# A change to a kernel

A Trainium2 kernel in raw Bass. Each change is traced through the code before it is run; then its result is given, and at the end why.

## The inputs

From the reference program:

~~~python
kernel_name = 'mk_adj_resnorm_d1_adj_r2_4501f5'
~~~

The reference program's inputs, by name, type and shape:

~~~text
x: float32 [8192, 128]
adj: float32 [8192, 8192]
L0_gnn_Wq: float32 [128, 128]
L0_gnn_bq: float32 [128]
L0_gnn_Wk: float32 [128, 128]
L0_gnn_bk: float32 [128]
L0_gnn_Wv: float32 [128, 128]
L0_gnn_bv: float32 [128]
L0_gnn_Ws: float32 [128, 128]
L0_gnn_bs: float32 [128]
L0_gnn_Wb: float32 [384, 1]
~~~

## The kernel

This version passes the check below. Parts that the changes do not touch are left out, as marked.

~~~python
import concourse.bass as bass
from concourse import mybir
from contextlib import ExitStack
F32 = mybir.dt.float32
BF16 = mybir.dt.bfloat16
U32 = mybir.dt.uint32
I32 = mybir.dt.int32
ALU = mybir.AluOpType
ACT = mybir.ActivationFunctionType
AX = mybir.AxisListType.X
P = 128
N = 8192
D = 128
H, C = 4, 32
T = N // P
SCALE = float(C) ** -0.5
EPS = 1e-5
MASKED = -1e30
FLOOR = -1e29
TINY = 1e-30
GROUP = 4
GROUPS = T // GROUP
PARTS = 4
PART = N // PARTS
ADJ_RING = PARTS + 1
SLABS = 16
WORD = N // SLABS
SLABS_A_PART = SLABS // PARTS
LEVELS = 3
CODE = 512
BASE = 127 * CODE
USED = -4.0e7
FIRST_PACKS = [4, 6, 9, 10]
FIRST_WORDS = 11
WINDOWS = [[2, 3], [4, 5, 6, 7]] + [list(range(t, t + 8)) for t in range(8, T, 8)]
WINDOW = 8
SCAN_FROM = WINDOWS[1][0]
LISTED = [0, 74, 61, 57, 49, 42, 40, 38, 34, 35, 34, 28, 33, 30, 28, 28, 28, 27, 26, 23, 23, 23, 24, 22, 22, 24, 23, 21,
          23, 21, 21, 19, 21, 21, 19, 17, 20, 21, 21, 18, 20, 19, 17, 22, 18, 19, 19, 17, 19, 16, 19, 22, 21, 17, 16, 21,
          19, 17, 17, 17, 17, 14, 16, 17]
STEP = 16
SLOTS_AT = {
# ... lines 43 to 51 left out
    26: (14, 14, 14, 14, 14, 13, 13, 13), 27: (13, 13, 13, 13, 13, 12, 12, 12), 28: (12, 12, 12, 12, 11, 11, 11, 11),
    29: (11, 11, 11, 11, 10, 10, 10, 10), 30: (10, 10, 9, 9, 9, 9, 9, 8), 31: (8, 8, 8, 7, 7, 7, 6, 5),
    32: (21, 19, 17, 17, 16, 16, 15, 15), 33: (14, 14, 14, 14, 14, 13, 13, 13), 34: (13, 13, 13, 12, 12, 12, 12, 12),
    35: (12, 12, 11, 11, 11, 11, 11, 11), 36: (11, 11, 10, 10, 10, 10, 10, 10), 37: (10, 10, 9, 9, 9, 9, 9, 9),
    38: (9, 8, 8, 8, 8, 8, 8, 8), 39: (7, 7, 7, 7, 6, 6, 5, 4), 40: (22, 17, 16, 15, 15, 14, 14, 14),
    41: (14, 13, 13, 13, 13, 12, 12, 12), 42: (12, 12, 11, 11, 11, 11, 11, 11), 43: (11, 11, 10, 10, 10, 10, 10, 10),
    44: (9, 9, 9, 9, 9, 9, 9, 9), 45: (8, 8, 8, 8, 8, 8, 8, 8), 46: (7, 7, 7, 7, 7, 7, 7, 6),
    47: (6, 6, 6, 6, 5, 5, 4, 3), 48: (22, 16, 15, 14, 14, 13, 13, 13), 49: (12, 12, 12, 12, 11, 11, 11, 11),
    50: (11, 11, 10, 10, 10, 10, 10, 10), 51: (10, 10, 9, 9, 9, 9, 9, 9), 52: (9, 9, 9, 8, 8, 8, 8, 8),
    53: (8, 8, 8, 7, 7, 7, 7, 7), 54: (7, 7, 7, 6, 6, 6, 6, 6), 55: (6, 5, 5, 5, 5, 4, 4, 4),
    56: (19, 15, 14, 13, 13, 12, 12, 12), 57: (12, 11, 11, 11, 11, 11, 10, 10), 58: (10, 10, 10, 10, 10, 9, 9, 9),
    59: (9, 9, 9, 9, 9, 9, 8, 8), 60: (8, 8, 8, 8, 8, 8, 7, 7), 61: (7, 7, 7, 7, 7, 7, 7, 6),
    62: (6, 6, 6, 6, 6, 6, 6, 5), 63: (5, 5, 5, 4, 4, 4, 3, 3)}
SLOTS = [SLOTS_AT[t][0] for t in range(T)]
TOP = 80
LANES = 96
MAX_S = 24
KV_SLOTS = 60
FLIGHT = 12
O_RING = 3
RECS = 10
STAGES = 7
REC = 212
LIST_AT = D
NODE_AT = D + TOP
DEGREE_MAX = 1023
GATHER_US = 1.3
SCAN_US = 15.0
LEAD = 4
BEHIND = 6
def chunks(p):
    n = -(-SLOTS[p] // MAX_S)
    return [SLOTS[p] // n + (c < SLOTS[p] % n) for c in range(n)]
def n_chunks(p):
    return len(chunks(p))
UNITS = [(p, c) for p in range(1, T) for c in range(n_chunks(p))]
UNIT_OF = {pc: k for k, pc in enumerate(UNITS)}
SIZES = [chunks(p)[c] for p, c in UNITS]
FOLD = 16
FOLDS = P // FOLD
FOLDED = {p: min(FOLDS, SLOTS_AT[p][0] - SLOTS_AT[p][1]) for p in (2, 4, 8, 16, 24, 40, 48)}
FOLD_AT = D + TOP + 1
FOLD_UNITS = {UNIT_OF[p, n_chunks(p) - 1]: i for i, p in enumerate(FOLDED)}
def folds(k):
    return FOLDED[UNITS[k][0]] if k in FOLD_UNITS else 0
def plain(k):
    return SIZES[k] - folds(k)
HELD = [plain(k) + (k in FOLD_UNITS) for k in range(len(UNITS))]
WINDOW_OF = {t: w for w, tiles in enumerate(WINDOWS) for t in tiles}
def half(k):
    return (HELD[k] + 1) // 2
def ring_plan():
    starts, free, pos = [], [], 0
    last = [0] * KV_SLOTS
    for k, s in enumerate(HELD):
        if pos + s > KV_SLOTS:
            pos = 0
        at_least = max(2 * (k + 1 - FLIGHT), 0)
        needs = [max([at_least] + last[pos:pos + i + 1]) for i in range(s)]
        for i in range(s):
            last[pos + i] = 2 * k + (1 if i < half(k) else 2)
        starts.append(pos)
        free.append(needs)
        pos += s
    return starts, free
START, FREE = ring_plan()
def scan_plan():
    at, t, credit = {}, WINDOWS[1][0], 0.0
    for k, (p, c) in enumerate(UNITS):
        credit = min(credit + GATHER_US * (HELD[k] + (2 if c == 0 else 0)) / SCAN_US, 1.5)
        if credit >= 1 and t < T:
            at[k], t, credit = t, t + 1, credit - 1
    return at
SCAN_AT = scan_plan()
LISTED_AT = {t: k for k, t in SCAN_AT.items()}
def list_rounds(t):
    return LISTED[t] // 8 + 1
def batch_plan():
    batches = [[1]]
    for tiles in WINDOWS:
        batches.append([tiles[0]])
        for t in tiles[1:]:
            last = batches[-1]
            if t < SCAN_FROM or list_rounds(t) != list_rounds(last[0]) or 8 * list_rounds(t) * (len(last) + 1) > LANES:
                batches.append([t])
            else:
                last.append(t)
    return batches
BATCHES = batch_plan()
BATCH_OF = {t: b for b in BATCHES for t in b}
def sort_plan():
    at = {}
    for b in BATCHES:
        if b[0] >= SCAN_FROM:
            for j, t in enumerate(b):
                at.setdefault(LISTED_AT[b[-1]] + j // 2, []).append(t)
    return at
SORT_AT = sort_plan()
KEYS_AT = {LISTED_AT[tiles[-1]]: w for w, tiles in enumerate(WINDOWS) if w > 0}
RANK_AT = {k + 1: w for k, w in KEYS_AT.items()}
PLACE_AT = {k + 2: w for k, w in KEYS_AT.items()}
def scatter_plan():
    at = {UNIT_OF[2, 0] - 1: 0}
    for k, w in KEYS_AT.items():
        last = UNIT_OF[WINDOWS[w][0], 0] - 1
        if w + 2 < len(WINDOWS):
            last = min(last, LISTED_AT[WINDOWS[w + 2][0]] - 1)
        at[min(k + 6, last)] = w
    return at
SCATTER_AT = scatter_plan()
def load_plan():
    at = {}
    scattered = {w: k for k, w in SCATTER_AT.items()}
    for p in range(WINDOWS[1][0], T):
        k = max(scattered[WINDOW_OF[p]], UNIT_OF[max(p - LEAD, 1), 0])
        at.setdefault(k, []).append(p)
    return at
LOAD_AT = load_plan()
DKEYS = 1024
DCHUNKS = N // DKEYS
LKEYS = 256
PEN = -2.0e27
FIRST_PIECE = 2
def piece_plan():
    begin, k = {}, FIRST_PIECE
    for c in range(DCHUNKS):
        for h in [None] + list(range(H)):
            while k in RANK_AT or k - 1 in RANK_AT:
                k += 1
            begin[k] = (c, h)
            k += 1
    return begin
PIECE_AT = piece_plan()
JOIN_AT = max(PIECE_AT) + 2
OVER_AT = max(PLACE_AT) + 1
LOOP_AT = OVER_AT + 2
STEPPED = [p for p in range(2, T) if UNIT_OF[p, 0] <= OVER_AT]
def rows_with(p, s):
    return STEP * sum(n > s for n in SLOTS_AT[p]) if p in STEPPED else P
def steps_down(p):
    return [(STEP * (g + 1), SLOTS[p] - n) for g, n in enumerate(SLOTS_AT[p])][::-1]
def head_no(c, h):
    return H * c + h
def heads_begun(k):
    return sum(h is not None for u, (c, h) in PIECE_AT.items() if u < k)
def windows_ranked(k):
    return 1 + sum(u <= k for u in RANK_AT)
def multi_upto(p):
    return sum(n_chunks(v) > 1 for v in range(1, p + 1))
def first_slot(p, c):
    return sum(chunks(p)[:c])
def slots_landed(k):
    return 16 * sum(s for j, s in enumerate(HELD[:k + 1]) if j % FLIGHT == k % FLIGHT)
def stores_of(b):
    return 16 * sum(g % STAGES == b for g in range(GROUPS))
def part_no(t, h):
    return PARTS * (t - 1) + h
def list_width(t):
    return max(LISTED[u] for u in WINDOWS[WINDOW_OF[t]]) if t > 1 else LISTED[1]
def rec_loads(p):
    return 16 * sum(1 + FOLDS * (u in FOLDED) for u in range(1, p + 1) if u % RECS == p % RECS)
def gnn_resnorm_kernel(nc, x, adj, Wq, bq, Wk, bk, Wv, bv, Ws, bs, Wb, x_cols, out):
    outer = ExitStack()
    with outer:
        kv_dram = nc.dram_tensor("kv_rows", (1 + N, 2 * D), F32, kind="Internal").ap()
        rec_dram = nc.dram_tensor("node_records", (N, REC), F32, kind="Internal").ap()
        late_dram = nc.dram_tensor("late_rows", (N, D), F32, kind="Internal").ap()
        def keep(name, shape, dt):
            return outer.enter_context(nc.sbuf_tensor(name, shape, dt))
        ident = keep("ident", [P, P], F32)
        gate_w = keep("gate_w", [P, 2 * D], F32)
# ... lines 223 to 233 left out
def sparse_tiles(nc, x, adj, Wq, bq, Wk, bk, Wv, bv, Ws, bs, Wb, kv_dram, x_cols, rec_dram, late_dram, ident, gate_w, eps_col, tile_list,
                 n_dense, n_late, w_all, b_row, bk_col, bq_col, ones, out):
    ctx = ExitStack()
    with ctx:
        def sb(name, shape, dt):
            return ctx.enter_context(nc.sbuf_tensor("s_" + name, shape, dt))
        def bank(name, width=512):
            return ctx.enter_context(nc.psum_tensor("s_" + name, [P, width], F32))
        def sem(name):
            return ctx.enter_context(nc.semaphore("s_" + name))
# ... lines 244 to 389 left out
        bits_ready = sem("bits_ready")
        first_listed = sem("first_listed")
        kv_summed = sem("kv_summed")
        kv_ready = sem("kv_ready")
        pad_stored = sem("pad_stored")
        kv_stored = [sem(f"kv_stored{i}") for i in range(STAGES)]
        adj_loaded = [sem(f"adj_loaded{i}") for i in range(ADJ_RING)]
        masked = sem("masked")
        part_packed = sem("part_packed")
        words_taken = sem("words_taken")
        words_checked = sem("words_checked")
        diag_ready = sem("diag_ready")
        keys_spread = sem("keys_spread")
        ranked = sem("ranked")
        spots_ready = sem("spots_ready")
        x_placed = [sem(f"x_placed{w}") for w in range(len(WINDOWS))]
        scattered = [sem(f"scattered{w}") for w in range(len(WINDOWS))]
        rec_loaded = [sem(f"rec_loaded{i}") for i in range(RECS)]
        gathered = [sem(f"gathered{i}") for i in range(FLIGHT)]
        rows_turned = sem("rows_turned")
        xs_ready = sem("xs_ready")
        q_ready = sem("q_ready")
        r_copied = sem("r_copied")
        q_used = sem("q_used")
        shifted = sem("shifted")
        expd = sem("expd")
        weighted = sem("weighted")
        summed = sem("summed")
        below_ready = sem("below_ready")
        share_ready = sem("share_ready")
        z_ready = sem("z_ready")
        ez_ready = sem("ez_ready")
        var_ready = sem("var_ready")
        y_ready = sem("y_ready")
        y_stored = [sem(f"y_stored{i}") for i in range(RECS)]
        over_ready = sem("over_ready")
        over_summed = sem("over_summed")
# ... lines 427 to 473 left out
        rec_in_u = rec_in[:].bitcast(U32)
        steps = [(tiles, k, SLOTS[tiles[k]] - SLOTS[tiles[k + 1]]) for tiles in WINDOWS for k in range(len(tiles) - 1)]
        POOL_CONSTS = 27 + len(steps) + len(WINDOWS) + (T - 1) + (WINDOW - 1) + sum(len(steps_down(p)) for p in STEPPED)
        def need(eng, sem, value):
            if value > 0:
                eng.wait_ge(sem, value)
        def iterations(eng):
            eng.wait_ge(list_ready, 1)
            return eng.value_load(n_dense[0:1, 0:1], min_val=1, max_val=(T - 1) * (N // LKEYS) + 1)
        block = ctx.enter_context(nc.Block())
        @block.sync
        def _(sp):
            for k, w in enumerate((Wk, Wv)):
                sp.dma_start(w_all[:, k * D:(k + 1) * D], w).then_inc(kv_weights, 16)
            for k, b in enumerate((bk, bv)):
                sp.dma_start(b_row[0:1, k * D:(k + 1) * D], b.rearrange("(a c) -> a c", a=1)).then_inc(kv_weights, 16)
            for k in range(4):
                sp.dma_start(xT[:, k * N // 4:(k + 1) * N // 4], x_cols[:, k * N // 4:(k + 1) * N // 4]).then_inc(x_loaded[k], 16)
            for k, w in enumerate((Wq, Ws)):
                sp.dma_start(w_all[:, (2 + k) * D:(3 + k) * D], w).then_inc(weights_in, 16)
            for k, b in enumerate((bq, bs)):
                sp.dma_start(b_row[0:1, (2 + k) * D:(3 + k) * D], b.rearrange("(a c) -> a c", a=1)).then_inc(weights_in, 16)
            sp.dma_start(wb_row, Wb.rearrange("c a -> a c")).then_inc(weights_in, 16)
# ... lines 497 to 500 left out
            def place_x(w):
                first, n = WINDOWS[w][0], len(WINDOWS[w])
                if w >= 2:
                    sp.wait_ge(scattered[w - 2], 16 * len(WINDOWS[w - 2]))
                sp.dma_start(rec[:, w % 2, 0:n, 0:D], x[first * P:(first + n) * P, :].rearrange("(j p) c -> p j c", p=P)
                             ).then_inc(x_placed[w], 16)
            def load_adj(q):
                t, h = 1 + q // PARTS, q % PARTS
                need(sp, masked, q - ADJ_RING + 1)
                sp.dma_start(adj_in[:, q % ADJ_RING], adj[t * P:(t + 1) * P, h * PART:(h + 1) * PART]
                             ).then_inc(adj_loaded[q % ADJ_RING], 16)
            def load_record(p):
                sp.wait_ge(scattered[WINDOW_OF[p]], 16 * len(WINDOWS[WINDOW_OF[p]]))
                need(sp, y_stored[p % RECS], 16 * ((p - 1) // RECS))
                if p not in FOLDED:
# ... lines 516 to 524 left out
            def load_dense_x(c):
                need(sp, d_pen_ready, c)
                sp.dma_start(d_in[:], x_cols[:, c * DKEYS:(c + 1) * DKEYS]).then_inc(d_x_loaded, 16)
            def load_dense_rows(c):
                need(sp, d_summed, H * c)
                sp.dma_start(d_v[:], kv_dram[1 + c * DKEYS:1 + (c + 1) * DKEYS, D:2 * D].rearrange("(b p) c -> p b c", p=P)
                             ).then_inc(d_v_loaded, 16)
                sp.wait_ge(d_projected, c + 1)
                sp.dma_start(d_in[:], adj[0:P, c * DKEYS:(c + 1) * DKEYS]).then_inc(d_adj_loaded, 16)
# ... lines 534 to 568 left out
            place_x(2)
            for k in range(len(UNITS)):
                if k in SCATTER_AT and 2 < SCATTER_AT[k] + 2 < len(WINDOWS):
                    place_x(SCATTER_AT[k] + 2)
                if k - 1 in PIECE_AT and PIECE_AT[k - 1][1] is None:
                    load_dense_rows(PIECE_AT[k - 1][0])
                for p in LOAD_AT.get(k, []):
                    load_record(p)
                if k + 2 in PIECE_AT and PIECE_AT[k + 2][1] is None:
                    load_dense_x(PIECE_AT[k + 2][0])
                if k == LOOP_AT + 1:
# ... lines 580 to 588 left out
            for r in range(RECS):
                sp.wait_ge(y_stored[r], 16 * sum(p % RECS == r for p in range(1, T)))
            with sp.Fori(0, n) as i:
                tile = sp.value_load(tile_list[0:1, bass.ds(i, 1)], min_val=0, max_val=T - 1)
# ... lines 593 to 597 left out
        def _(pool):
# ... lines 599 to 602 left out
            nc.gpsimd.memset(place_w[:], 1.0).then_inc(consts, 1)
            pool.wait_ge(consts, 5)
            nc.gpsimd.affine_select(out=ident[:], in_=ident[:], compare_op=ALU.not_equal, fill=1.0, base=0,
                                    pattern=[[-1, P]], channel_multiplier=1).then_inc(consts, 1)
            pool.wait_ge(consts, 6)
            nc.gpsimd.iota(words[64:65, :], pattern=[[0, 2], [1, WORD // 2]], base=0, channel_multiplier=0,
                           allow_small_or_imprecise_dtypes=True).then_inc(consts, 1)
            pool.wait_ge(consts, 7)
            nc.gpsimd.iota(order[:], pattern=[[-1, T]], base=T, channel_multiplier=0,
                           allow_small_or_imprecise_dtypes=True).then_inc(consts, 1)
            pool.wait_ge(consts, 8)
            nc.gpsimd.iota(node_id[:], pattern=[[P, T]], base=0, channel_multiplier=1).then_inc(consts, 1)
            pool.wait_ge(consts, 9)
            nc.gpsimd.iota(node_key[:], pattern=[[-P, T]], base=N - 1, channel_multiplier=-1,
                           allow_small_or_imprecise_dtypes=True).then_inc(consts, 1)
# ... lines 618 to 633 left out
            nc.gpsimd.memset(rec[:, :, :, D:], 0.0).then_inc(consts, 1)
            for t in range(1, T):
                nc.gpsimd.memset(listed[:, t:t + 1], float(8 * list_rounds(t))).then_inc(consts, 1)
            for tiles in WINDOWS:
                nc.gpsimd.memset(slot_last[:, tiles[0]:tiles[-1] + 1], float(SLOTS[tiles[-1]])).then_inc(consts, 1)
            for k in range(WINDOW - 1):
                nc.gpsimd.memset(rank_edge[:, k:k + 1], float(P * (k + 1))).then_inc(consts, 1)
            pool.wait_ge(consts, 27)
            for tiles, k, step in steps:
                nc.gpsimd.memset(slot_step[:, tiles[0]:tiles[-1] + 1, k:k + 1], float(step)).then_inc(consts, 1)
            for g in range(P // STEP):
                pool.wait_ge(consts, POOL_CONSTS - (P // STEP - g) * len(STEPPED))
                for p in STEPPED:
                    rows, n = steps_down(p)[g]
                    nc.gpsimd.memset(least_empty[0:rows, p:p + 1], float(n)).then_inc(consts, 1)
            pool.wait_ge(consts, POOL_CONSTS)
            last_node = pool.to_reg(N - 1)
            last_row = pool.to_reg(N)
            def scatter_records(w):
                pool.wait_ge(x_placed[w], 16)
                pool.wait_ge(spots_ready, w + 1)
                for j, t in enumerate(WINDOWS[w]):
                    nc.gpsimd.indirect_dma_start(
                        out=rec_dram[:, :], out_offset=bass.IndirectOffsetOnAxis(ap=spot[:, t:t + 1], axis=0),
                        in_=rec[:, w % 2, j], in_offset=None,
                        bounds_check=last_node, oob_is_err=False).then_inc(scattered[w], 16)
            def store_rows(p):
                r = p % RECS
                pool.wait_ge(y_ready, p)
                nc.gpsimd.indirect_dma_start(
                    out=out[:, :], out_offset=bass.IndirectOffsetOnAxis(ap=rec_in_u[:, r, NODE_AT:NODE_AT + 1], axis=0),
                    in_=y_out[:, r], in_offset=None,
                    bounds_check=last_node, oob_is_err=False).then_inc(y_stored[r], 16)
            for b in range(STAGES):
                pool.wait_ge(kv_stored[b], stores_of(b))
            pool.wait_ge(pad_stored, 16 * 2)
            pool.wait_ge(d_q_summed, 1)
            for k, (p, c) in enumerate(UNITS):
                if k in SCATTER_AT:
                    scatter_records(SCATTER_AT[k])
                if c == 0 and p > 1:
                    pool.wait_ge(rec_loaded[p % RECS], rec_loads(p))
                for s in range(HELD[k]):
                    if s == 0 or FREE[k][s] > FREE[k][s - 1]:
                        need(pool, summed, FREE[k][s])
                    if p == 1 and (first_slot(1, c) + s) % 8 == 0:
                        pool.wait_ge(first_listed, (first_slot(1, c) + s) // 8 + 1)
                    col, n = LIST_AT + first_slot(p, c) + s, rows_with(p, first_slot(p, c) + s)
                    if s == plain(k):
                        col, n = FOLD_AT, P
                    nc.gpsimd.indirect_dma_start(
                        out=kv[0:n, START[k] + s], out_offset=None, in_=kv_dram[:, :],
                        in_offset=bass.IndirectOffsetOnAxis(ap=rec_in_u[0:n, p % RECS, col:col + 1], axis=0),
                        bounds_check=last_row, oob_is_err=False).then_inc(gathered[k % FLIGHT], 16)
                if c == n_chunks(p) - 1 and p > BEHIND:
                    store_rows(p - BEHIND)
            for p in range(T - BEHIND, T):
                store_rows(p)
        @block.tensor
        def _(pe):
            def project_kv(g):
                pe.wait_ge(x_loaded[g // 4], 16)
                for half in range(2):
                    b = 2 * g + half
                    need(pe, kv_ready, b + 1 - 4)
                    for j in range(2):
                        k = g * GROUP + 2 * half + j
                        last = nc.tensor.matmul(ps_kv[b % 4][:, j * 2 * D:(j + 1) * 2 * D], xT[:, k * P:(k + 1) * P],
                                                w_all[:, 0:2 * D], start=True, stop=True)
                    last.then_inc(kv_summed, 1)
            def pack_part(t, h):
                w, k = ps_w[t % 2], part_no(t, h)
                if h == 0:
                    need(pe, words_checked, t - 2)
                    nc.tensor.matmul(w[:], place_w[:], place[:], start=True, stop=False)
                pe.wait_ge(masked, k + 1)
                for s in range(SLABS_A_PART):
                    slab = h * SLABS_A_PART + s
                    last = nc.tensor.matmul(w[:], bit_w[:, slab], mask[:, k % 2, s * WORD:(s + 1) * WORD],
                                            start=False, stop=(slab == SLABS - 1))
                last.then_inc(part_packed, 1)
            def pack_words(t):
                for h in range(PARTS):
                    pack_part(t, h)
            def spread_keys(w):
                n = len(WINDOWS[w])
                pe.wait_ge(diag_ready, w + 1)
                pe.wait_ge(d_q_ready, 1)
                need(pe, ranked, w)
                for b in range(0, n, 4):
                    m = min(n - b, 4)
                    last = nc.tensor.matmul(ps_key[:, b * P:(b + m) * P], ones_sq[:],
                                            diag[:, b:b + m].rearrange("p a c -> p (a c)"), start=True, stop=True)
                last.then_inc(keys_spread, 1)
            def turn_rows(p):
                pe.wait_ge(rec_loaded[p % RECS], rec_loads(p))
                need(pe, xs_ready, p - 1)
                nc.tensor.transpose(ps_x[:, 0:P], rec_in[:, p % RECS, 0:D], ident[:]).then_inc(rows_turned, 1)
            def project_qr(p):
                pe.wait_ge(xs_ready, p)
                need(pe, q_used, p - 2)
                if p in FOLDED:
                    nc.tensor.matmul(fold_q[p % 2], ones[:], b_row[0:1, 2 * D:3 * D], start=True, stop=False)
                    nc.tensor.matmul(fold_q[p % 2], fold_xs[:], w_all[:, 2 * D:3 * D], start=False, stop=True)
                nc.tensor.matmul(ps_q[p % 2][:, 0:2 * D], ones[:], b_row[0:1, 2 * D:4 * D], start=True, stop=False)
                nc.tensor.matmul(ps_q[p % 2][:, 0:2 * D], xs[:, p % 2], w_all[:, 2 * D:4 * D], start=False,
                                 stop=True).then_inc(q_ready, 1)
            def gather_fold(k):
                pe.wait_ge(fold_ready, 1)
                pe.wait_ge(fold_scored, FOLD_UNITS[k] + 1)
                nc.tensor.matmul(fold_rows[:, 0:folds(k) * H], fold_w[:], fold_x[:, 0:folds(k) * H], start=True,
                                 stop=True).then_inc(fold_gathered, 1)
            def spread_fold(k):
                pe.wait_ge(fold_expd, FOLD_UNITS[k] + 1)
                nc.tensor.matmul(fold_back[:, 0:folds(k) * H],
                                 fold_t[0:FOLD, :],
                                 fold_e[:, 0:folds(k) * H], start=True, stop=True).then_inc(fold_spread, 1)
            def begin_piece(k):
# ... lines 752 to 763 left out
                for b in range(DKEYS // 512):
                    nc.tensor.matmul(ps_key[:, b * 512:(b + 1) * 512], d_qT[h * C:(h + 1) * C, :],
                                     d_kT[h * C:(h + 1) * C, b * 512:(b + 1) * 512], start=True, stop=False)
                    last = nc.tensor.matmul(ps_key[:, b * 512:(b + 1) * 512], bit_w[:, 0], d_pen[:, b * 512:(b + 1) * 512],
                                            start=False, stop=True)
                last.then_inc(d_scored, 1)
            def turn_piece(k):
                c, h = PIECE_AT[k]
                pe.wait_ge(d_expd, head_no(c, h) + 1)
                for b in range(DKEYS // P):
                    last = nc.tensor.transpose(ps_key[:, b * P:(b + 1) * P], d_e[:, b * P:(b + 1) * P], ident[:])
                last.then_inc(d_turned, 1)
            def sum_piece(k):
                c, h = PIECE_AT[k]
                pe.wait_ge(d_wT_ready, head_no(c, h) + 1)
                pe.wait_ge(d_v_loaded, 16 * (c + 1))
                for b in range(DKEYS // P):
                    last = nc.tensor.matmul(ps_key[:, 0:C], d_wT[:, b * P:(b + 1) * P], d_v[:, b, h * C:(h + 1) * C],
                                            start=(b == 0), stop=(b == DKEYS // P - 1))
                last.then_inc(d_summed, 1)
            def fallback():
                n = iterations(pe)
                with pe.Fori(0, n) as i:
# ... lines 787 to 789 left out
                    nc.tensor.matmul(ps_key[:, LKEYS:LKEYS + P], w_all[:, 2 * D:3 * D], x_in, start=True, stop=True)
                    nc.tensor.matmul(ps_key[:, 512:512 + D], ones[:], b_row[0:1, 3 * D:4 * D], start=True, stop=False)
                    nc.tensor.matmul(ps_key[:, 512:512 + D], x_in, w_all[:, 3 * D:4 * D], start=False,
                                     stop=True).then_inc(l_projected, 1)
                    pe.wait_ge(l_copied, i + 1)
                    pe.wait_ge(l_pen_ready, i + 1)
                    for h in range(H):
# ... lines 797 to 799 left out
                        nc.tensor.matmul(s, d_kT[h * C:(h + 1) * C, 512:512 + P], d_kT[h * C:(h + 1) * C, 640:640 + LKEYS],
                                         start=True, stop=False)
                        nc.tensor.matmul(s, bit_w[:, 0], d_pen[:, 0:LKEYS], start=False, stop=True).then_inc(l_scored, 1)
                    pe.wait_ge(l_expd, i + 1)
                    for b in range(H * LKEYS // P):
# ... lines 805 to 833 left out
            nc.tensor.matmul(ps_key[:, 0:P], w_all[:, 2 * D:3 * D], xT[:, 0:P], start=True, stop=True)
            nc.tensor.matmul(ps_key[:, P:2 * P], ones[:], b_row[0:1, 3 * D:4 * D], start=True, stop=False)
            nc.tensor.matmul(ps_key[:, P:2 * P], xT[:, 0:P], w_all[:, 3 * D:4 * D], start=False,
                             stop=True).then_inc(d_q_summed, 1)
# ... lines 838 to 842 left out
            for k, (p, c) in enumerate(UNITS):
# ... lines 844 to 878 left out
                if k == OVER_AT:
                    pe.wait_ge(over_ready, 1)
                    pe.wait_ge(ranked, len(WINDOWS))
                    pe.wait_ge(d_copied, H * DCHUNKS)
                    nc.tensor.matmul(ps_key[0:1, 0:T], one_col[:], over[:], start=True, stop=True).then_inc(over_summed, 1)
# ... lines 884 to 886 left out
        def _(act):
            act.preload_act_table_set("natural_log_exp_and_others")
            def mask_part(t, h):
                q = part_no(t, h)
                act.wait_ge(adj_loaded[q % ADJ_RING], 16 * (q // ADJ_RING + 1))
                need(act, part_packed, q - 1)
                nc.scalar.activation(mask[:, q % 2], adj_in[:, q % ADJ_RING], ACT.Sign,
                                     accum_out=edges[:, t, h:h + 1]).then_inc(masked, 1)
            def check_words(t):
                act.wait_ge(words_taken, t)
                nc.scalar.activation(ps_w[t % 2][:], ps_w[t % 2][:], ACT.Sign, bias=floor_col[:],
                                     accum_out=not_below[:, t:t + 1]).then_inc(words_checked, 1)
            def mask_tile(t):
                for h in range(PARTS):
                    mask_part(t, h)
            def rank_window(w):
                n = len(WINDOWS[w])
                act.wait_ge(keys_spread, w + 1)
                for t in WINDOWS[w]:
                    act.drain()
                    last = nc.scalar.activation(signs[:, 0:n * P], ps_key[:, 0:n * P], ACT.Sign, bias=neg_key[:, t:t + 1],
                                                accum_out=ahead[:, t:t + 1])
                last.then_inc(ranked, 1)
            def copy_xs(p):
                act.wait_ge(rows_turned, p)
                need(act, q_ready, p - 2)
                if p in FOLDED:
                    nc.scalar.copy(fold_xs[:].rearrange("p (g r) -> p g r", g=FOLDS),
                                   ps_x[:, 0:FOLD].unsqueeze(1).to_broadcast([P, FOLDS, FOLD]))
                nc.scalar.copy(xs[:, p % 2], ps_x[:, 0:P]).then_inc(xs_ready, 1)
            def copy_r(p):
                act.wait_ge(q_ready, p)
                nc.scalar.copy(o_r[:, p % O_RING, D:2 * D], ps_q[p % 2][:, D:2 * D]).then_inc(r_copied, 1)
            def exp_chunk(k):
                p, w = UNITS[k][0], SIZES[k] * H
                act.wait_ge(shifted, k + 1)
                if k in FOLD_UNITS:
                    nc.scalar.activation(fold_e[:, 0:folds(k) * H], sc[0:FOLD, H + plain(k) * H:H + w], ACT.Exp,
                                         scale=SCALE).then_inc(fold_expd, 1)
                nc.scalar.activation(e[p % 2][:, 0:w], sc[:, H:H + w], ACT.Exp, scale=SCALE).then_inc(expd, 1)
            def gate_exp(p):
                r = p % 2
                act.wait_ge(z_ready, p)
                nc.scalar.activation(ez[:, r:r + 1], z[:, r:r + 1], ACT.Exp, scale=-1.0)
                act.drain()
                nc.scalar.activation(gate_d[:, r:r + 1], ez[:, r:r + 1], ACT.Identity, bias=one_col[:]).then_inc(ez_ready, 1)
# ... lines 933 to 945 left out
            def copy_keys(k):
                c = PIECE_AT[k][0]
                act.wait_ge(d_projected, c + 1)
                nc.scalar.activation(d_kT[:], ps_key[:], ACT.Identity, bias=bk_col[:]).then_inc(d_kT_ready, 1)
            def exp_piece(k):
                c, h = PIECE_AT[k]
                act.wait_ge(d_shifted, head_no(c, h) + 1)
                nc.scalar.activation(d_e[:], ps_key[:], ACT.Exp, bias=d_shift[:, c, h:h + 1], scale=SCALE,
                                     accum_out=d_den[:, c, h:h + 1]).then_inc(d_expd, 1)
            def copy_turned(k):
                act.wait_ge(d_turned, head_no(*PIECE_AT[k]) + 1)
                nc.scalar.copy(d_wT[:], ps_key[:]).then_inc(d_wT_ready, 1)
            def copy_sums(k):
                c, h = PIECE_AT[k]
                act.wait_ge(d_summed, head_no(c, h) + 1)
                nc.scalar.copy(d_part[:, c, h * C:(h + 1) * C], ps_key[:, 0:C]).then_inc(d_copied, 1)
            def finish_first():
                act.wait_ge(d_z_ready, 1)
                nc.scalar.activation(d_ez[:], d_z[:], ACT.Exp, scale=-1.0).then_inc(d_ez_ready, 1)
                act.wait_ge(d_var_ready, 1)
                nc.scalar.activation(d_lnv[:], d_mv[:, 1:2], ACT.Ln, bias=eps_col[:])
                act.drain()
                nc.scalar.activation(d_rstd[:], d_lnv[:], ACT.Exp, scale=-0.5).then_inc(d_rstd_ready, 1)
# ... lines 969 to 1011 left out
            mask_tile(4)
            for k, (p, c) in enumerate(UNITS):
                t = SCAN_AT.get(k, T)
                scan = t + 1 < T
                if scan:
                    mask_part(t + 1, 0)
                    mask_part(t + 1, 1)
                ends = c == n_chunks(p) - 1 and p + 1 < T
                if ends:
                    copy_xs(p + 1)
                begun, ended = PIECE_AT.get(k), PIECE_AT.get(k - 1)
                if ended and ended[1] is not None:
                    copy_sums(k - 1)
                exp_chunk(k)
                if k and UNITS[k - 1][1] == 0 and UNITS[k - 1][0] > 1:
                    normalize(UNITS[k - 1][0] - 1)
                if scan:
                    mask_part(t + 1, 2)
                    mask_part(t + 1, 3)
                if begun and begun[1] is None:
                    copy_keys(k)
                if c == 0 and p > 1:
                    gate_exp(p - 1)
                if ends:
                    copy_r(p + 1)
                if begun and begun[1] is not None:
                    exp_piece(k)
                if t < T:
                    check_words(t)
                if begun and begun[1] is not None:
                    copy_turned(k)
                n = n_chunks(p)
                if n > 1 and c == n - 1:
                    r = p % 2
                    act.wait_ge(below_ready, multi_upto(p))
# ... lines 1047 to 1054 left out
                if k == LOOP_AT:
                    fallback()
            if UNITS[-1][1] == 0:
                normalize(T - 2)
            gate_exp(T - 1)
            normalize(T - 1)
        @block.vector
        def _(dve):
            def score_fold(k):
                p, n = UNITS[k][0], folds(k)
                part = kv[:, START[k] + plain(k), 0:D]
                nc.vector.tensor_tensor(part, part, fold_q[p % 2], ALU.mult)
                dve.drain()
                nc.vector.tensor_reduce(fold_s[:], part.rearrange("p (h c) -> p h c", h=H), AX, ALU.add)
                dve.drain()
                nc.vector.tensor_tensor(fold_x[:, 0:n * H].rearrange("p (g h) -> p g h", h=H),
                                        fold_s[:].unsqueeze(1).to_broadcast([P, n, H]),
                                        fold_mask[:, 0:n].unsqueeze(2).to_broadcast([P, n, H]),
                                        ALU.mult).then_inc(fold_scored, 1)
            def weigh_fold(k):
                n = folds(k)
                dve.wait_ge(fold_spread, FOLD_UNITS[k] + 1)
                nc.vector.tensor_tensor(fold_x[:, 0:n * H].rearrange("p (g h) -> p g h", h=H),
                                        fold_back[:, 0:n * H].rearrange("p (g h) -> p g h", h=H),
                                        fold_mask[:, 0:n].unsqueeze(2).to_broadcast([P, n, H]), ALU.mult)
                dve.drain()
                nc.vector.tensor_reduce(fold_s[:], fold_x[:, 0:n * H].rearrange("p (g h) -> p h g", h=H), AX, ALU.add)
                dve.drain()
                v = kv[:, START[k] + plain(k), D:2 * D].rearrange("p (h c) -> p h c", h=H)
                return nc.vector.tensor_tensor(v, v, fold_s[:].unsqueeze(2).to_broadcast([P, H, C]), ALU.mult)
            def score_chunk(k):
                p, c = UNITS[k]
                r, b, s = p % 2, START[k], SIZES[k]
                if c == 0:
                    dve.wait_ge(rec_loaded[p % RECS], rec_loads(p))
                    nc.vector.tensor_scalar(empty[:, 0:SLOTS[p]], rec_in_u[:, p % RECS, LIST_AT:LIST_AT + SLOTS[p]],
                                            0.5, 0.0, ALU.is_lt, ALU.add, accum_out=empties[:, p:p + 1])
                    dve.wait_ge(r_copied, p)
                dve.wait_ge(gathered[k % FLIGHT], slots_landed(k))
                if k in FOLD_UNITS:
                    score_fold(k)
                m = plain(k)
                part = kv[:, b:b + m, 0:D]
                nc.vector.tensor_tensor(part, part, ps_q[r][:, 0:D].unsqueeze(1).to_broadcast([P, m, D]), ALU.mult)
                dve.drain()
                nc.vector.tensor_reduce(raw[:, 0:m * H].rearrange("p (s h) -> p s h", h=H), part.rearrange("p s (h c) -> p s h c", h=H), AX, ALU.add)
                if k in FOLD_UNITS:
                    dve.wait_ge(fold_gathered, FOLD_UNITS[k] + 1)
                    nc.vector.tensor_copy(raw[0:FOLD, m * H:s * H], fold_rows[:, 0:folds(k) * H])
                dve.drain()
                sc_sh = sc[:, H:(1 + s) * H].rearrange("p (s h) -> p s h", h=H)
                o = first_slot(p, c)
                nc.vector.scalar_tensor_tensor(
                    out=sc_sh, in0=empty[:, o:o + s].unsqueeze(2).to_broadcast([P, s, H]), scalar=MASKED,
                    in1=raw[:, 0:s * H].rearrange("p (s h) -> p s h", h=H), op0=ALU.mult, op1=ALU.add)
                dve.drain()
                nc.vector.tensor_reduce(peak[:, r, c], sc[:, 0:(1 + s) * H].rearrange("p (s h) -> p h s", h=H), AX,
# ... lines 1112 to 1115 left out
            def weigh_chunk(k):
                p, c = UNITS[k]
                r, b, s = p % 2, START[k], SIZES[k]
                dve.wait_ge(expd, k + 1)
# ... lines 1120 to 1146 left out
            def decode_words(batch):
                m, n = len(batch), 8 * list_rounds(batch[0])
                every = m * n
                nc.vector.tensor_copy(wint[:, 0:every], wtop[:, 0:every])
# ... lines 1151 to 1177 left out
            def write_rows(slots, codes, first, end):
                return nc.vector.tensor_scalar(slots[..., LIST_AT + first:LIST_AT + end], codes[..., first:end],
                                               float(BASE - 1), float(BASE - 1), ALU.max, ALU.subtract)
            def sort_rows(t):
                rounds, j = list_rounds(t), BATCH_OF[t].index(t)
                n = 8 * rounds
                all_cand, got = cand[:, :, j * n:(j + 1) * n], top[:, j * n:(j + 1) * n]
                for k in range(rounds):
                    nc.vector.max(got[:, 8 * k:8 * k + 8], all_cand)
                    dve.drain()
                    if t == 1:
                        write_rows(rec_in_u[:, 1], got, 8 * k, 8 * k + 8).then_inc(first_listed, 1)
                    if k + 1 < rounds:
                        nc.vector.match_replace(all_cand, got[:, 8 * k:8 * k + 8], all_cand, 0.0)
                        dve.drain()
            def write_lists(batch):
                t, m, n = batch[0], len(batch), 8 * list_rounds(batch[0])
                w = WINDOW_OF[t]
                j, width = t - WINDOWS[w][0], list_width(t)
                slots = rec_u[:, w % 2, j:j + m]
                if w >= 2 and t == WINDOWS[w][0]:
                    dve.wait_ge(scattered[w - 2], 16 * len(WINDOWS[w - 2]))
                if n < width:
                    nc.vector.memset(slots[:, :, LIST_AT + n:LIST_AT + width], 0.0)
                write_rows(slots, top[:, 0:m * n].rearrange("p (t n) -> p t n", t=m), 0, min(n, width))
            def count_unused(batch):
                m, n = len(batch), 8 * list_rounds(batch[0])
                nc.vector.tensor_scalar(spare[:, 0:m * n], top[:, 0:m * n], float(BASE), None, ALU.is_lt)
                dve.drain()
                nc.vector.tensor_reduce(unused[:, batch[0]:batch[-1] + 1],
                                        spare[:, 0:m * n].rearrange("p (t n) -> p t n", t=m), AX, ALU.add)
            def list_edges(t):
                decode_words([t])
                if t == 1:
                    nc.vector.tensor_copy(rec_in_u[:, 1, NODE_AT:NODE_AT + 1], node_id[:, 1:2])
                dve.drain()
                sort_rows(t)
                if t > 1:
                    write_lists([t])
                count_unused([t])
                dve.drain()
            def make_keys(w):
                tiles, n = slice(WINDOWS[w][0], WINDOWS[w][-1] + 1), len(WINDOWS[w])
                dve.drain()
                nc.vector.tensor_reduce(degree[:, tiles], edges[:, tiles], AX, ALU.add)
# ... lines 1223 to 1231 left out
            def find_spots(w):
                first, n = WINDOWS[w][0], len(WINDOWS[w])
                tiles = slice(first, first + n)
                dve.wait_ge(ranked, w + 1)
                nc.vector.tensor_copy(rec_u[:, w % 2, 0:n, NODE_AT], node_id[:, tiles])
                nc.vector.tensor_scalar(rank[:, tiles], ahead[:, tiles], 0.5, 0.5 * (n * P - 1), ALU.mult, ALU.add)
                nc.vector.tensor_scalar(spot[:, tiles], ahead[:, tiles], 0.5, 0.5 * (n * P - 1) + first * P, ALU.mult,
                                        ALU.add).then_inc(spots_ready, 1)
            def join_chunks(p):
                r, n = p % 2, n_chunks(p)
                dve.drain()
                nc.vector.tensor_reduce(mtop[:], peak[:, r, 0:n].rearrange("p n h -> p h n"), AX, ALU.max)
                dve.drain()
                nc.vector.tensor_tensor(below[:, r, 0:n], peak[:, r, 0:n], mtop[:].unsqueeze(1).to_broadcast([P, n, H]),
                                        ALU.subtract).then_inc(below_ready, 1)
# ... lines 1247 to 1276 left out
            def gate(p):
                r = p % 2
                dve.wait_ge(ez_ready, p)
                need(dve, y_ready, p - 2)
                nc.vector.reciprocal(beta[:], gate_d[:, r:r + 1])
                dve.drain()
                nc.vector.scalar_tensor_tensor(out=y[:, r], in0=diff[:], scalar=beta[:], in1=base[:], op0=ALU.mult,
                                               op1=ALU.add)
                dve.drain()
                nc.vector.bn_stats(stats[:], y[:, r])
                dve.drain()
                nc.vector.bn_aggr(mv[:, r], stats[:]).then_inc(var_ready, 1)
            def shift_piece(k):
                c, h = PIECE_AT[k]
                dve.wait_ge(d_scored, head_no(c, h) + 1)
                nc.vector.tensor_reduce(d_max[:], ps_key[:], AX, ALU.max)
                dve.drain()
                nc.vector.tensor_scalar(d_shift[:, c, h:h + 1], d_max[:], FLOOR, -SCALE, ALU.max,
                                        ALU.mult).then_inc(d_shifted, 1)
            def mark_piece(k):
                c = PIECE_AT[k][0]
                dve.wait_ge(d_adj_loaded, 16 * (c + 1))
                need(dve, d_scored, H * c)
                nc.vector.tensor_scalar(d_pen[:], d_in[:], 0.0, PEN, ALU.is_equal, ALU.mult).then_inc(d_pen_ready, 1)
            def compare_chunks():
                dve.drain()
                nc.vector.tensor_reduce(d_low[:], d_shift[:].rearrange("p n h -> p h n"), AX, ALU.min)
                dve.drain()
                nc.vector.tensor_tensor(d_share[:], d_low[:].unsqueeze(1).to_broadcast([P, DCHUNKS, H]), d_shift[:],
                                        ALU.subtract).then_inc(d_low_ready, 1)
# ... lines 1307 to 1448 left out
            def add_kv_bias(g):
                need(dve, kv_stored[g % STAGES], 16 * (g // STAGES))
                for half in range(2):
                    b = 2 * g + half
                    if g >= FIRST_WORDS:
                        dve.drain()
                        take_words(1, b - 2 * FIRST_WORDS, b - 2 * FIRST_WORDS + 1)
                    dve.wait_ge(kv_summed, b + 1)
                    nc.vector.tensor_tensor(kv_stage[:, g % STAGES, 2 * half:2 * half + 2],
                                            ps_kv[b % 4].rearrange("p (j c) -> p j c", j=2),
                                            b_kv.unsqueeze(1).to_broadcast([P, 2, 2 * D]), ALU.add).then_inc(kv_ready, 1)
# ... lines 1460 to 1526 left out
_INS = ['x', 'adj', 'L0_gnn_Wq', 'L0_gnn_bq', 'L0_gnn_Wk', 'L0_gnn_bk', 'L0_gnn_Wv', 'L0_gnn_bv', 'L0_gnn_Ws',
        'L0_gnn_bs', 'L0_gnn_Wb']
def kernel(**inputs):
# ... lines 1530 to 1535 left out
    for name in _INS:
        a = _np.ascontiguousarray(inputs[name])
        arrays[f"in_{name}"] = a
        args.append(nc.dram_tensor(f"in_{name}", a.shape, _mybir.dt.from_np(a.dtype), kind="ExternalInput").ap())
    cols = _np.ascontiguousarray(inputs['x'].T)
    arrays["in_x_cols"] = cols
    args.append(nc.dram_tensor("in_x_cols", cols.shape, _mybir.dt.from_np(cols.dtype), kind="ExternalInput").ap())
    args.append(nc.dram_tensor("out_rows", (8192, 128), _mybir.dt.float32, kind="ExternalOutput").ap())
# ... lines 1544 to 1547 left out
~~~

## The check

Each version is built for the chip and then run in the instruction-level simulator with its race detector on. The run must end, and the outputs must be finite and agree with the reference within bounds. A version can fail by a data race, a semaphore race, a deadlock, NaN or inf, wrong values, a read of memory that it has not written, or a refusal by the build. The simulator fills memory that was never written with NaN and refuses most reads of bytes that still belong to an earlier tile.

## Change 1, to the kernel above

~~~diff
--- before.py
+++ after.py
@@ -97,6 +97,9 @@
 def plain(k):
     return SIZES[k] - folds(k)
 HELD = [plain(k) + (k in FOLD_UNITS) for k in range(len(UNITS))]
+ORDER = [(k, s) for k in range(len(UNITS)) for s in range(HELD[k])]
+ORDER_OF = {ks: i for i, ks in enumerate(ORDER)}
+OPEN = 2
 WINDOW_OF = {t: w for w, tiles in enumerate(WINDOWS) for t in tiles}
 def half(k):
     return (HELD[k] + 1) // 2
@@ -649,6 +652,10 @@
             pool.wait_ge(consts, POOL_CONSTS)
             last_node = pool.to_reg(N - 1)
             last_row = pool.to_reg(N)
+            def wait_landed(i):
+                if i >= 0:
+                    k, s = ORDER[i]
+                    pool.wait_ge(gathered[k % FLIGHT], slots_landed(k) - 16 * (HELD[k] - 1 - s))
             def scatter_records(w):
                 pool.wait_ge(x_placed[w], 16)
                 pool.wait_ge(spots_ready, w + 1)
@@ -681,6 +688,7 @@
                     col, n = LIST_AT + first_slot(p, c) + s, rows_with(p, first_slot(p, c) + s)
                     if s == plain(k):
                         col, n = FOLD_AT, P
+                    wait_landed(ORDER_OF[k, s] - OPEN)
                     nc.gpsimd.indirect_dma_start(
                         out=kv[0:n, START[k] + s], out_offset=None, in_=kv_dram[:, :],
                         in_offset=bass.IndirectOffsetOnAxis(ap=rec_in_u[0:n, p % RECS, col:col + 1], axis=0),
~~~

### Trace

1. Hunks in order.
 - Hunk 1: three module names. `ORDER` flattens all (unit, slot) pairs in issue order, `ORDER_OF` inverts it, and `OPEN = 2`. These are Python values only; no buffer is touched.
 - Hunk 2: a closure `wait_landed(i)` on the Pool queue, which waits on `gathered[k % FLIGHT]` at a partial count for slot s of unit k.
 - Hunk 3: a call `wait_landed(ORDER_OF[k, s] - OPEN)` before each indirect gather into `kv[0:n, START[k] + s]`. No tile, bank, shape or index expression changes.

2. Names and indices. `HELD` stands on the line above `ORDER`, and `UNITS` comes earlier. `ORDER_OF[k, s]` exists for every s in `range(HELD[k])`, which is the gather loop's range. `k, s = ORDER[i]` is local to `wait_landed`, so the caller's k and s are untouched. For i = -2 and -1 the `if i >= 0` guard skips the wait. `slots_landed` is defined at module level. Closed.

3. Is the awaited count right? `slots_landed(k)` is 16 times the slots of all units up to k sharing the semaphore. Subtracting `16 * (HELD[k] - 1 - s)` leaves the count through slot s.
 - First trips, unit 0: s=0 and s=1 wait for nothing new. s=2 looks at (0, 0) and waits for 16; s=3 looks at (0, 1) and waits for 32.
 - Middle trip, the one unit of p=40: SLOTS is 22, folds are min(8, 22-17)=5, plain is 17, HELD is 18. Its s=17 waits for the count through its s=15, which is slots_landed minus 32. Its s=0 and s=1 look back at the preceding units' last slots, perhaps on another semaphore.
 - Last trip, p=63: SLOTS 5, HELD 5. s=4 waits for slots_landed minus 32, the count through s=2.
 The arithmetic is consistent.

4. Can the Pool queue stall for ever? Each wait names a gather issued two places earlier on the same Pool queue, and that DMA needs nothing further from Pool once issued. The target never exceeds the increments already issued. No cycle is added: `summed` was already awaited before the gather, and the final count DVE awaits is unchanged. No deadlock arises here.

5. Is the data still guarded? DVE waits `gathered[k % FLIGHT] >= slots_landed(k)` before `score_fold` and the multiply on `kv`, the full count of the unit. Reuse of a kv slot is still held by `need(pool, summed, FREE[k][s])`. The new waits guard no byte; they only throttle. No data race or stale read comes from them.

6. Is the new wait met by one definite set of increments? At unit 0, s=2, both (0, 0) and (0, 1) have been issued, each with `.then_inc(gathered[k % FLIGHT], 16)` on `gathered[0]`. Nothing waited for (0, 0) before (0, 1) was issued, since i = 1 - 2 is negative. The wait is `gathered[0] >= 16`. Is (0, 0) ordered before (0, 1) by sharing the Pool queue? The Trainium skill's DMA page says completion cannot be taken in issue order across the engines, and that with two DMAs in flight on one semaphore a wait for the earlier multiple of 16 can be met by the later one's increments. So 16 can come from (0, 0), from (0, 1), or from a mixture. This suspicion stays open and becomes the finding.

7. Does an earlier wait remove the ambiguity later? At s=3 the wait is 32 while (0, 1) and (0, 2) may both be open: they can supply it in either order. Each trip with s >= 2 repeats this, since s-2 and s-1 belong to the same unit and semaphore. Across a unit border it differs: at s=1 the awaited slot is the last of unit k-1, whose total is complete on that semaphore, while the open (k, 0) sits on the next one. Those trips are clean.

8. Did the kernel already contain this pattern? Its printed wait on `gathered` asks for all issued increments of a unit. Unit k+12 cannot begin its gathers until `at_least = 2 * (k + 1 - FLIGHT)` in `ring_plan` shows the earlier unit summed. So each semaphore previously had unambiguous whole-unit totals. The partial counts are new.

9. Left out: parts of `score_chunk`, `weigh_chunk` and `load_record`; none can order two gathers issued back to back by Pool. `SLOTS_AT[1]` is unprinted too, but p=40 and p=63 show units of 18 and 5 slots, so the pattern occurs regardless.

10. Weighing. Values, addresses, counts and liveness hold. The one fault is in the code on every schedule: a partial-count wait on a semaphore with two unordered DMAs outstanding. It should first be reported in the first unit holding three or more slots, as a semaphore race, although output values would be right.

Verdict before the run: it fails with a semaphore race (chance of passing: 12 in 100).

### Result

The version failed with a semaphore race.

~~~text
SemaphoreRace: Pool (I-1630) waits for semaphore $171 s_gathered0 >= 16, which can be met by Pool (I-1627) (incremented it to 16) and also by Pool (I-1628) (incremented it to 32): on hardware the wait may pass after either.
~~~

## Trying a fix

Step 6 found this fault: I-1627 and I-1628 are the gathers of slots 0 and 1 of unit 0, both open on `s_gathered0` at the wait for 16. A repair can give open gathers different semaphores, so `gathered` turns by place in `ORDER`, and the DVE wait follows.

~~~diff
--- before.py
+++ after.py
@@ -204,6 +204,6 @@
 def first_slot(p, c):
     return sum(chunks(p)[:c])
-def slots_landed(k):
-    return 16 * sum(s for j, s in enumerate(HELD[:k + 1]) if j % FLIGHT == k % FLIGHT)
+def slots_landed(i):
+    return 16 * (i // FLIGHT + 1)
 def stores_of(b):
     return 16 * sum(g % STAGES == b for g in range(GROUPS))
@@ -655,6 +655,5 @@
             def wait_landed(i):
                 if i >= 0:
-                    k, s = ORDER[i]
-                    pool.wait_ge(gathered[k % FLIGHT], slots_landed(k) - 16 * (HELD[k] - 1 - s))
+                    pool.wait_ge(gathered[i % FLIGHT], slots_landed(i))
             def scatter_records(w):
                 pool.wait_ge(x_placed[w], 16)
@@ -693,5 +692,5 @@
                         out=kv[0:n, START[k] + s], out_offset=None, in_=kv_dram[:, :],
                         in_offset=bass.IndirectOffsetOnAxis(ap=rec_in_u[0:n, p % RECS, col:col + 1], axis=0),
-                        bounds_check=last_row, oob_is_err=False).then_inc(gathered[k % FLIGHT], 16)
+                        bounds_check=last_row, oob_is_err=False).then_inc(gathered[ORDER_OF[k, s] % FLIGHT], 16)
                 if c == n_chunks(p) - 1 and p > BEHIND:
                     store_rows(p - BEHIND)
@@ -1099,5 +1098,7 @@
                                             0.5, 0.0, ALU.is_lt, ALU.add, accum_out=empties[:, p:p + 1])
                     dve.wait_ge(r_copied, p)
-                dve.wait_ge(gathered[k % FLIGHT], slots_landed(k))
+                end = ORDER_OF[k, HELD[k] - 1]
+                for i in range(max(end + 1 - OPEN, 0), end + 1):
+                    dve.wait_ge(gathered[i % FLIGHT], slots_landed(i))
                 if k in FOLD_UNITS:
                     score_fold(k)
~~~

Gather i + 12, the next on the semaphore of gather i, is issued after Pool has waited for i, so no wait has two candidates. DVE waits for a unit's last two gathers; Pool's waits place the earlier ones before them. The risk is a left-out line that still uses `gathered` or `slots_landed` by unit, or a detector that does not follow the chain through Pool. Both seem unlikely, and no semaphore is added. Chance of passing: 86 in 100.

The patched version passed the check.

The pass confirms that turning `gathered` by place in `ORDER` cures the fault: each count now names one gather (the patched version was not run on a chip). It keeps `OPEN = 2` and gives up only one semaphore per unit, so DVE relies on Pool's waits for a unit's earlier gathers. The forecast guessed at left-out uses of `gathered`; none spoiled this run. No hunk was run alone. Different semaphores are one repair and not the only one: by the printed code, `OPEN = 1` with the old semaphores would make each wait ask for every increment issued on its semaphore, with only one gather open; that was not run.

## Why change 1 failed

The rule is the message's: a wait for a count must not be satisfiable by either of two unordered increments. The Trainium skill's DMA page agrees: two DMAs in flight on one semaphore can fill an earlier count between them. Before the change, DVE waited for the unit's full total, and `at_least` held back the next user of that semaphore.

On a chip the wait could pass early too, but the printed code ties no byte to it: DVE still waits for the unit's full total and kv reuse waits on `summed`. Only the throttle loosens.

The trace in hindsight. Step 6 decided it, and the recounts of step 3 hold for p=40 and p=63. Step 7 leaves a gap: at s=0 of a later unit the awaited slot is the second-last of the unit before, whose last gather is open on the same semaphore. That trip is ambiguous too wherever that unit holds at least two slots.

Step 10 is therefore too narrow in expecting the first report in a unit of three or more slots. The message fits such a unit 0 but does not prove it: `SLOTS_AT[1]` is left out, and with two slots in unit 0 the same wait would stand at s=0 of unit 1.

The patched version covers the unit border as well, because its semaphores follow `ORDER` and not the unit. Step 5's claim that the new wait guards no byte holds for change 1. In the patched version it no longer does: DVE waits for only the last two gathers and takes the earlier ones through Pool's waits.

To carry over. When a change adds a wait for a partial count on a DMA semaphore, list the increments of that semaphore that the count leaves out: each must be ordered after the wait, or after the increments that the wait counts. Two DMAs open at once are not so ordered, even from one queue, so the count does not name which landed.
